# A change to a kernel

A Trainium2 kernel in raw Bass. Each change is traced through the code before it is run; then its result is given, and at the end why.

## The inputs

The reference program's inputs, by name, type and shape:

~~~text
x: float32 [64, 32, 512]
ctx_1024: float32 [64, 257, 512]
mask_Bx1x1xS2_fk0: float32 [64, 1, 1, 257]
L0_xattn_Wq: float32 [512, 512]
L0_xattn_bq: float32 [512]
L0_xattn_Wk: float32 [512, 512]
L0_xattn_bk: float32 [512]
L0_xattn_Wv: float32 [512, 512]
L0_xattn_bv: float32 [512]
L0_xattn_Wo: float32 [512, 512]
L0_xattn_bo: float32 [512]
L0_attn_in_proj_w: float32 [512, 2048]
L0_attn_conv_w: float32 [1024, 1, 4]
L0_attn_conv_b: float32 [1024]
L0_attn_x_proj_w: float32 [1024, 33]
L0_attn_dt_w: float32 [1024]
L0_attn_dt_b: float32 [1024]
L0_attn_A_log: float32 [1024, 16]
L0_attn_D: float32 [1024]
L0_attn_out_proj_w: float32 [1024, 512]
L0_ffn_w1: float32 [2048, 512]
L0_ffn_b1: float32 [2048]
L0_ffn_w2: float32 [512, 2048]
L0_ffn_b2: float32 [512]
~~~

## The kernel

This version passes the check below. Parts that the changes do not touch are left out, as marked.

~~~python
from contextlib import ExitStack
import concourse.bass as bass
import numpy as np
from concourse import mybir
P = 128
ALU = mybir.AluOpType
ACT = mybir.ActivationFunctionType
AX = mybir.AxisListType
F32 = mybir.dt.float32
BF16 = mybir.dt.bfloat16
B, S, D = 64, 32, 512
KEYS = 257
H, DEPTH = 16, 32
DI, NS, TAPS = 1024, 16, 4
FF = 2048
DC, IC, FC = D // P, DI // P, FF // P
BT = P // S
NT = B // BT
HC = P // DEPTH
KF = 2 * P
# ... lines 21 to 27 left out
def wait(engine, semaphore, value):
    if isinstance(value, int) and value <= 0:
        return
    engine.wait_ge(semaphore, value)
def perceiver_kernel(nc, x, ctx_kv, mask, Wq, bq, Wk, bk, Wv, bv, Wo, bo, Win, conv_w, conv_b, Wx,
# ... lines 33 to 40 left out
    w1q_dram = nc.dram_tensor("w1q_dram", [FF, D], BF16, kind="Internal").ap()
    w2q_dram = nc.dram_tensor("w2q_dram", [D, FF], BF16, kind="Internal").ap()
    with ExitStack() as ctx:
        def sem(name):
            return ctx.enter_context(nc.semaphore(name))
        bank = [ctx.enter_context(nc.psum_tensor(f"bank{i}", [P, 512], F32)) for i in range(8)]
        def keep(name, shape, dt=F32):
            return ctx.enter_context(nc.sbuf_tensor(name, shape, dt))
        idf = keep("idf", [P, P])
# ... lines 50 to 84 left out
        xD = sb("xD", [P, IC, P])
# ... lines 86 to 88 left out
        ctx_sb = sb("ctx_sb", [P, 2, D])
# ... lines 90 to 114 left out
        wstage = [staging.enter_context(nc.sbuf_tensor("wstage0", [P, WORDS], F32))]
        staging.enter_context(nc.sbuf_tensor("between", [P, (before_rows - before_mamba) // 4 - WORDS], F32))
        wstage.append(staging.enter_context(nc.sbuf_tensor("wstage1", [P, WORDS], F32)))
# ... lines 118 to 124 left out
        w1qT = sc("w1qT", [P, DC, FF], BF16)
# ... lines 126 to 137 left out
        def state(i):
            return hb[:, (i + 1) % 2]
        w1q = h_sb[:, 2:4, :].rearrange("p a b -> p (a b)").bitcast(BF16).rearrange("p (i d) -> p i d", d=D)
        w2q = h_sb[:, 0:2, :].rearrange("p a b -> p (a b)").bitcast(BF16).rearrange("p (j f) -> p j f", f=FF)
# ... lines 142 to 170 left out
        ctx_loaded = sem("ctx_loaded")
        mask_loaded = sem("mask_loaded")
        mask_scaled = sem("mask_scaled")
        ctxT_psum = sem("ctxT_psum")
        ctxT_copied = sem("ctxT_copied")
        k_psum = sem("k_psum")
        k_copied = sem("k_copied")
        v_psum = sem("v_psum")
        v_copied = sem("v_copied")
# ... lines 180 to 195 left out
        xnT_copied = sem("xnT_copied")
# ... lines 197 to 224 left out
        y_step = sem("y_step")
        tail_fed = sem("tail_fed")
# ... lines 227 to 232 stand in the diff
        out_psum = sem("out_psum")
        x2_ready = sem("x2_ready")
# ... lines 235 to 240 left out
        wf_loaded = [sem(f"wf_loaded{i}") for i in range(4)]
        w_max = sem("w_max")
# ... lines 243 to 249 stand in the diff
        rows_copied = sem("rows_copied")
        wT_psum = sem("wT_psum")
# ... lines 252 to 270 left out
        CHAIN = [(0, 0), (0, 1), (0, 2)]
        for c in range(1, IC):
# ... lines 273 to 285 stand in the diff
        LAST, PREV = NT - 1, NT - 2
        def item(t, c):
            return c - 5 if t == PREV else c + 3
        def tail(part):
            part.x1_write(LAST)
# ... lines 291 to 313 stand in the diff
            part.sum_states(PREV, 6)
            part.rows_load(LAST, 0)
            part.scan(PREV, 7)
            part.mamba_steps(LAST)
            part.mamba_softplus(LAST)
            part.weigh(PREV, 7)
            part.gate(PREV, 6)
            part.rows_load(LAST, 1)
            part.mamba_gate(LAST, 0)
            part.gate_kept(PREV)
# ... lines 324 to 326 left out
            part.sum_states(PREV, 7)
            part.feed(LAST, 0)
            part.decays(LAST, ((1, 0), (1, 1)))
            part.gate_silu(LAST)
            part.gate(PREV, 7)
# ... lines 332 to 334 left out
            part.mamba_out(PREV)
            for c in range(1, IC):
# ... lines 337 to 352 stand in the diff
                if c > 1:
                    part.out_part(LAST, c - 1)
                if c == 2:
                    part.out_transpose(PREV, 0)
# ... lines 357 to 365 left out
            part.out_max(LAST)
            part.top_spread()
            part.out_transpose(LAST, 0)
# ... lines 369 to 382 stand in the diff
            part.keys_copy(0, 0)
            part.keys_copy(0, 1)
# ... lines 385 to 388 left out
            def interval(ta, tm, to, more):
                here, front, back = ta is not None, tm is not None, to is not None
                for b in range(BT):
                    following = here and (b < BT - 1 or more)
                    g = ta * BT + b if here else None
                    keys = DC * (g + 2) if following else 0
                    def place(name):
                        if back:
                            part.decays(to, FINISH_DECAYS.get((b, name), ()))
                            part.scans(to, FINISH.get((b, name), ()))
                        if front:
                            part.decays(tm, BEGIN_DECAYS.get((b, name), ()))
                            part.scans(tm, BEGIN.get((b, name), ()))
                        if not front and not back:
# ... lines 403 to 414 stand in the diff
                            part.load_context(g + 2)
                    if b == 0 and here and more:
                        part.load_x(ta + 1)
                    if b == 1 and front:
                        part.dt_row(tm, keys)
                    if b == 1 and here and more:
# ... lines 421 to 430 stand in the diff
                        place("a")
                    place("m")
                    if b == 1 and front:
                        part.rows_load(tm, 0)
                        part.mamba_steps(tm)
                    if b == 2 and here and more:
                        part.ln_q_rows(ta + 1)
                    if b == 3 and here and more:
                        part.q_product(ta + 1)
# ... lines 440 to 466 stand in the diff
                    if b == 1 and front:
                        part.mamba_softplus(tm)
                        part.mamba_gate(tm, keys)
                        part.mamba_dt(tm)
                    place("b")
                    if b > 0 and here:
# ... lines 473 to 478 stand in the diff
                    if b == 3 and back:
                        part.out_rows(to)
                    if b == 3 and front:
                        part.mamba_skip(tm)
# ... lines 483 to 489 stand in the diff
                        part.mamba_conv(tm)
                    place("c")
                    if b == 3 and back:
                        part.out_max(to)
                    if b == 1 and back:
                        part.mamba_gated(to)
                    if b == 1 and front:
                        part.mamba_u(tm)
                    if here:
                        part.weigh_values(g, ta, b)
                    if b == 0 and here and not front:
                        part.last_values()
                    if b == 0 and front:
                        part.mamba_silu(tm)
                    if b == 2 and here and not front:
                        part.bias_table()
                    place("w")
                    if b == 1 and back:
                        part.mamba_out(to)
# ... lines 509 to 521 stand in the diff
                    place("e")
                    if b == 3 and front:
                        part.mamba_keep(tm)
                    if b == 3 and back:
                        part.out_transpose(to, keys)
                    if b == 3 and here:
                        part.wo_product(ta, keys)
# ... lines 529 to 532 left out
                interval(t, t - 1, t - 2, True)
            interval(NT - 1, NT - 2, NT - 3, False)
            tail(part)
# ... lines 536 to 547 stand in the diff
            def group_keys(self): pass
            def last_values(self): pass
            def ln_q(self, t): pass
# ... lines 551 to 560 left out
            def normalise(self, g): pass
# ... lines 562 to 565 left out
            def mamba_norm(self, t): pass
            def mamba_rows(self, t): pass
            def mamba_turn(self, t, keys): pass
            def mamba_transpose(self, t, keys): pass
# ... lines 570 to 576 left out
            def mamba_bcd(self, t, keys): pass
# ... lines 578 to 585 left out
            def decays(self, t, halves): pass
# ... lines 587 to 604 left out
            def out_max(self, t): pass
            def out_transpose(self, t, keys): pass
# ... lines 607 to 609 left out
            return zs_last if t == LAST else zs[:]
        def tile_rows(t):
            return bass.ds(t * P, P)
# ... lines 613 to 621 stand in the diff
                return w[0][FF // 2 * i:FF // 2 * (i + 1), :].rearrange("(i p) d -> p i d", p=P)
            return w[1][D // 2 * (i - 2):D // 2 * (i - 1), :].rearrange("(j p) f -> p j f", p=P)
        def weight_rows(tile, i):
# ... lines 625 to 637 left out
        def _(sp):
            sp.dma_start(idf[:], ident_f).then_inc(ident_loaded, 16)
            sp.dma_start(ln_out[0:B, :], ctx_kv[:, KEYS - 1, :]).then_inc(last_rows, 16)
            class Loads(Part):
                def load_context(self, g):
                    wait(sp, ctxT_psum, 2 * g)
                    sp.dma_start(ctx_sb[:], ctx_kv[g, 0:KF, :].rearrange("(h p) d -> p h d", p=P)
                                 ).then_inc(ctx_loaded, 16)
# ... lines 646 to 675 left out
                def mamba_bcd(self, t, keys):
                    for i in range(2):
                        wait(sp, bc_loaded[i], 16 * t)
                    sp.wait_ge(bcd_copied, t + 1)
                    sp.dma_start(bcd_dram, bcd[:]).then_inc(bcd_stored, 16)
                    sp.wait_ge(bcd_stored, 16 * (t + 1))
                    apart(sp)
                def rows_load(self, t, i):
                    if isinstance(t, int) and t == LAST:
                        if i == 0:
                            sp.wait_ge(tail_fed, item(PREV, IC - 1))
                        else:
                            sp.wait_ge(tail_weighed, 2 * item(PREV, IC - 1) + 2)
# ... lines 689 to 701 left out
                def weights_prepare(self, b, name):
# ... lines 703 to 706 left out
                    if b == BT - 1 and name == "e":
                        store_weight_piece(3)
                def ffn_prefetch(self):
# ... lines 710 to 722 stand in the diff
            def load_weight_piece(i):
                wait(sp, w_quantised, 2 * (i - 1))
                sp.dma_start(weight_rows(wstage[i % 2][:], i), weight_piece((w1, w2), i)).then_inc(wf_loaded[i], 16)
            def store_weight_piece(i):
                sp.wait_ge(w_quantised, 2 * (i + 1))
                sp.dma_start(weight_piece((w1q_dram, w2q_dram), i), weight_rows(hb_words, i)).then_inc(wq_stored[i], 16)
# ... lines 729 to 759 left out
            sp.wait_ge(h_psum, NT * P // TB * FC)
# ... lines 761 to 774 left out
        def _(pe):
            pe.wait_ge(ident_loaded, 16)
            pe.wait_ge(last_rows, 16)
            for c in range(DC):
                last = pe.transpose(bank[7][:, c * B:(c + 1) * B], ln_out[0:B, c * P:(c + 1) * P], idf[0:B, 0:B])
            last.then_inc(lastT_psum, 1)
            def spread(out, column):
                return pe.matmul(out, column.broadcast_to([P, P]), idf[:], start=True, stop=True)
            class Products(Part):
# ... lines 784 to 802 stand in the diff
                        for c in range(DC):
                            last = pe.matmul(bank[5][:, m * B:(m + 1) * B], wv_sb[:, c, m * P:(m + 1) * P], hb[:, 0, c, 0:B],
                                             start=(c == 0), stop=(c == DC - 1))
                    last.then_inc(last_psum, 1)
                def kv_keys(self, g, b, ta, tm, to, more):
# ... lines 808 to 811 left out
                    for j in range(2):
                        if b == 0 and j == 0 and to is not None:
                            wait(pe, xn3T_copied, to)
                        if b == 0 and j == 1:
                            wait(pe, x1_ready, ta)
                        if b == 1 and j == 0 and tm is not None:
                            pe.wait_ge(bcd_copied, tm + 1)
                        if b == 1 and j == 1 and tm is not None:
                            pe.wait_ge(dtrow_copied, tm + 1)
                        if b == 2 and tm is not None:
                            pe.wait_ge(zs_ready, 2 * tm + j + 1)
                        if b == 3 and j == 1 and more:
                            pe.wait_ge(q_ready, ta + 2)
                        for m in (2 * j, 2 * j + 1):
                            for c in range(DC):
                                if m == 0:
                                    pe.wait_ge(ctxT_copied, DC * g + c + 1)
                                last = pe.matmul(bank[6 + j][:, (m % 2) * KF:(m % 2 + 1) * KF],
# ... lines 830 to 843 stand in the diff
                    pe.wait_ge(k_copied, DC * (g + 1))
                    if isinstance(g, int) and g == 0:
# ... lines 846 to 854 left out
                    for j in range(HC):
                        for m in range(DC):
                            rows = slice(m * DEPTH, (m + 1) * DEPTH)
# ... lines 858 to 867 left out
                def weigh_values(self, g, t, b):
                    pe.wait_ge(v_copied, 2 * (g + 1))
# ... lines 870 to 882 left out
                def wo_product(self, t, keys):
                    pe.wait_ge(o_copied, HC * BT * (t + 1))
                    wait(pe, k_copied, keys)
# ... lines 886 to 888 left out
                def q_transpose(self, t):
                    pe.wait_ge(ln_done[0], t + 1)
                    pe.wait_ge(v_copied, 1 if isinstance(t, int) and t == 0 else 2 * BT * t - 1)
# ... lines 892 to 894 left out
                def q_product(self, t):
# ... lines 896 to 900 left out
                    pe.wait_ge(xnT_copied, t + 1)
# ... lines 902 to 906 left out
                def mamba_turn(self, t, keys):
                    if isinstance(t, int) and t == 0:
                        pe.wait_ge(w_loaded, 16 * OTHER_DMAS)
                    pe.wait_ge(ln_done[1], t + 1)
                    wait(pe, scored, keys - DC)
                    if not (isinstance(t, int) and t < 2):
                        pe.wait_ge(xn3T_copied, t - 1)
                    for c in range(DC):
                        last = pe.transpose(bank[5][:, c * P:(c + 1) * P], ln_out[:, c * P:(c + 1) * P], idf[:])
                    last.then_inc(xn2T_psum, 1)
# ... lines 917 to 923 left out
                def mamba_in(self, t, keys):
                    wait(pe, k_copied, keys - DC // 2)
                    pe.wait_ge(xn2T_copied, t + 1)
                    self.in_product(0)
                    wait(pe, k_copied, keys)
                    wait(pe, x1_ready, t + 1)
                    self.in_product(1)
                def mamba_gate(self, t, keys):
                    wait(pe, k_copied, keys - DC // 2)
                    pe.wait_ge(bcd_copied, t + 1)
                    self.in_product(2)
                    wait(pe, k_copied, keys)
# ... lines 936 to 938 left out
                def mamba_bcd(self, t, keys):
                    pe.wait_ge(xs_ready, t + 1)
                    wait(pe, k_copied, keys)
                    pe.wait_ge(xpad_ready, 2 * (t + 1))
                    for c in range(IC):
                        last = pe.matmul(bank[6][0:2 * NS + 1, 0:P], wx_sb[:, c, :], xs[:, c, :],
                                         start=(c == 0), stop=(c == IC - 1))
                    last.then_inc(bcd_psum, 1)
                def dt_row(self, t, keys):
                    pe.wait_ge(bcd_copied, t + 1)
                    wait(pe, k_copied, keys - DC if not isinstance(keys, int) or keys else 0)
# ... lines 950 to 956 left out
                def weights_transpose(self, pieces):
                    for n in pieces:
                        pe.wait_ge(wq_loaded[n // FC], 16)
                        if n == 0:
                            pe.wait_ge(x1_ready, NT)
# ... lines 962 to 980 stand in the diff
                    pe.wait_ge(tail_gated, item(t, c) + 1)
                    last = pe.matmul(bank[5][:], gates(t)[:, c, :], wout_sb[:, c, :], start=(c == 0), stop=(c == IC - 1))
                    if c == IC - 1:
                        last.then_inc(out_psum, 1)
                def out_transpose(self, t, keys):
                    pe.wait_ge(ln_done[2], t + 1)
                    wait(pe, k_copied, keys)
                    pe.wait_ge(zs_ready, 2 * NT if isinstance(t, int) and t == NT - 1 else 2 * (t + 2))
                    for c in range(DC):
                        last = pe.transpose(bank[6][:, c * P:(c + 1) * P], ln_out[:, c * P:(c + 1) * P], idf[:])
# ... lines 991 to 993 left out
            with pe.Fori(0, NT * P // TB) as i:
                for f in range(FC):
                    pe.wait_ge(h_ready, FC * i + f + 1)
# ... lines 997 to 1027 left out
        def _(act):
            act.wait_ge(setup_pool, 2)
            class Functions(Part):
                def weights_transpose(self, pieces):
                    act.wait_ge(x1_ready, NT)
                    for n in pieces:
                        act.wait_ge(wT_psum, n + 1)
                        act.copy(wT_out(n), wT_in(n)).then_inc(wT_copied, 1)
                def kv_transpose(self, g, rows):
                    wait(act, k_psum, 2 * g)
                    wait(act, v_psum, 2 * g)
                    if isinstance(g, int) and g == 0:
                        act.wait_ge(lastT_negated, 1)
                    for c in range(DC):
                        if c % 2 == 0:
                            act.wait_ge(ctxT_psum, 2 * g + c // 2 + 1)
                        act.activation(ctxT[:, c, :], bank[c // 2][:, (c % 2) * KF:(c % 2 + 1) * KF], ACT.Identity,
                                       bias=lastT[:, c, bass.ds(g, 1)]).then_inc(ctxT_copied, 1)
# ... lines 1046 to 1049 left out
                def keys_copy(self, g, j):
                    if isinstance(g, int) and g == 0 and j == 0:
                        act.wait_ge(bqkv_loaded, 16 * BQKV_DMAS)
                    wait(act, qk_psum, DC * g)
                    act.wait_ge(k_psum, 2 * g + j + 1)
                    for m in (2 * j, 2 * j + 1):
                        act.activation(KT[:, m, 0:KF], bank[6 + j][:, (m % 2) * KF:(m % 2 + 1) * KF],
                                       ACT.Identity, bias=bqkv[:, 1, m:m + 1]).then_inc(k_copied, 1)
                def values_copy(self, g, h):
                    wait(act, o_psum, g)
                    act.wait_ge(v_psum, 2 * g + h + 1)
                    act.copy(V[:, h, :], bank[h][:]).then_inc(v_copied, 1)
# ... lines 1062 to 1064 left out
                def q_transpose(self, t):
                    act.wait_ge(xnT_psum, t + 1)
                    wait(act, q_psum, t)
                    act.copy(xnT[:].rearrange("p c q -> p (c q)"), bank[0][:]).then_inc(xnT_copied, 1)
# ... lines 1069 to 1091 left out
                def q_spread(self, t):
                    act.wait_ge(q_psum, t + 1)
                    wait(act, qk_psum, DC * BT * t)
# ... lines 1095 to 1098 left out
                def normalise(self, g):
                    act.wait_ge(recip_done, g + 1)
                    for m in range(DC):
                        act.mul(Pr[:, m, 0:KF], Pr[:, m, 0:KF], soft[:, 2, m:m + 1]).then_inc(p_ready, 1)
                def weigh_values(self, g, t, b):
# ... lines 1104 to 1106 left out
                    for j in range(HC):
                        rows = slice(j * DEPTH, (j + 1) * DEPTH)
# ... lines 1109 to 1116 left out
                def mamba_transpose(self, t, keys):
                    if isinstance(t, int) and t == 0:
                        act.wait_ge(w_loaded, 16 * OTHER_DMAS)
                    act.wait_ge(xn2T_psum, t + 1)
                    wait(act, in_psum, 4 * t)
                    act.copy(xn2T[:].rearrange("p c q -> p (c q)"), bank[5][:]).then_inc(xn2T_copied, 1)
# ... lines 1123 to 1128 left out
                def mamba_taps(self, t, q):
# ... lines 1130 to 1135 left out
                    for c in range(4 * q, 4 * q + 4):
                        act.activation(xs[:, c, :].rearrange("p (b s) -> p b s", s=S),
                                       xpad[:, c * BT:(c + 1) * BT, TAPS - 1:], ACT.Identity,
                                       scale=convw[:, c, TAPS - 1:TAPS], bias=chan[:, 0, c:c + 1]
                                       ).then_inc(tap_done, 1)
# ... lines 1141 to 1146 stand in the diff
                    wait(act, bcd_stored, 16 * t)
                    wait(act, dtrow_psum, t)
                    act.copy(bcd[:], bank[6][0:2 * NS + 1, 0:P]).then_inc(bcd_copied, 1)
                def dt_row(self, t, keys):
                    act.wait_ge(dtrow_psum, t + 1)
                    wait(act, dt_step, 10 * t)
                    act.copy(BC[:, 2 * NS, :], bank[7][:, 0:P]).then_inc(dtrow_copied, 1)
# ... lines 1154 to 1176 left out
                def decays(self, t, halves):
                    first = isinstance(t, int) and t == 0
                    for c, half in halves:
                        if half == 0:
                            act.wait_ge(dt_step, 10 * t + (9 if c < IC // 2 else 10))
                            if isinstance(t, int) and t == LAST:
                                act.wait_ge(tail_scanned, item(t, c) - 2)
                            elif c >= 2:
                                act.wait_ge(scan_step, 4 * IC * t + DONE[c - 2, 1])
                            elif not first:
                                act.wait_ge(scan_step, 4 * IC * (t - 1) + DONE[IC - 2 + c, 1])
                        for n in range(NS // 2 * half, NS // 2 * (half + 1)):
                            last = act.activation(
                                dA[:, c % 2, n * BT:(n + 1) * BT, 1:],
                                dt[:, c, :].rearrange("p (b s) -> p b s", s=S)[:, :, 1:],
                                ACT.Exp, scale=A_sb[:, c, n:n + 1])
                        if half == 1:
                            last.then_inc(dA_ready, 1)
# ... lines 1195 to 1205 left out
            with act.Fori(0, NT * P // TB) as i:
                for f in range(FC):
                    act.wait_ge(h_psum, FC * i + f + 1)
# ... lines 1209 to 1211 left out
            act.wait_ge(h_ready, 8 + FC * (NT * P // TB))
# ... lines 1213 to 1224 left out
        def _(pool):
# ... lines 1226 to 1228 left out
            def rstd(i, t):
# ... lines 1230 to 1232 left out
                pool.tensor_scalar(stats[:, i, 8:9], stats[:, i, 7:8], LN_EPS, None, ALU.add).then_inc(ln_rstd[i], 1)
# ... lines 1234 to 1239 left out
            class Side(Part):
# ... lines 1241 to 1247 left out
                def residual(self, t):
# ... lines 1249 to 1252 left out
                    else:
                        pool.wait_ge(bias_loaded, 16 * BT * (t + 1))
                        apart(pool)
                        pool.tensor_tensor(xbo[:], x_sb[:], bo_sb[:], ALU.add).then_inc(xbo_ready, 1)
                def mamba_norm(self, t):
                    rstd(1, t)
# ... lines 1259 to 1272 left out
                def out_rstd(self, t):
# ... lines 1274 to 1277 left out
                    pool.tensor_scalar(xmax[:, 1:2], stats[:, 2, 11:12], stats[:, 2, 9:10], stats[:, 2, 10:11],
                                       ALU.mult, ALU.add).then_inc(max_step, 1)
# ... lines 1280 to 1289 left out
            with pool.Fori(0, NT // 4) as i:
                for q in range(4):
                    pool.wait_ge(x2_loaded[q], 16 * (i + 1))
                    pool.tensor_tensor(x2r[:, q, :], x2r[:, q, :], brow, ALU.add).then_inc(xb_ready, 1)
        @block.vector
        def _(dve):
# ... lines 1296 to 1301 left out
            def layernorm_statistics(i, t, rows):
                dve.bn_stats(stats[:, i, 0:6], rows).then_inc(ln_stat[i], 1)
# ... lines 1304 to 1312 left out
            class Elementwise(Part):
# ... lines 1314 to 1330 left out
                def weights_scale(self, i):
# ... lines 1332 to 1336 left out
                    rows = weight_rows(wstage[i % 2][:], i)
                    for k in range(n):
                        at = n * (i % 2) + k
                        dve.tensor_scalar(rows[:, k, :], rows[:, k, :], fs[:, row + 1, at:at + 1], ROUND,
                                          ALU.mult, ALU.add).then_inc(w_scaled, 1)
                def weights_round(self, i, half):
                    if half == 0:
                        dve.wait_ge(w_scaled, (FC // 2, FC, FC + DC // 2, FC + DC)[i])
                        if i > 0:
                            dve.wait_ge(wq_stored[i - 1], 16)
# ... lines 1347 to 1354 left out
                def ln_q_rows(self, t):
                    if isinstance(t, int) and t == 0:
                        dve.wait_ge(bqkv_loaded, 16 * BQKV_DMAS)
                        dve.tensor_copy(KT[:, :, KF:KEYS], bqkv[:, 1, :].unsqueeze(2)).then_inc(kcol_ready, 1)
# ... lines 1359 to 1368 left out
                def last_values(self):
                    dve.wait_ge(last_psum, 1)
                    dve.tensor_tensor(last_vT, bank[5][:, 0:DC * B].rearrange("p (m b) -> p m b", b=B),
                                      bqkv[:, 2, :].unsqueeze(2).broadcast_to([P, DC, B]), ALU.add).then_inc(last_vT_ready, 1)
                def score_pass(self, g, m):
                    dve.wait_ge(qk_psum, DC * g + m + 1)
                    apart(dve)
                    dve.tensor_tensor_reduce(Pr[:, m, :], bank[2 + m][:, 0:KEYS], maskn[:], 1.0, HIGHEST,
                                             ALU.add, ALU.min, soft[:, 0, m:m + 1]).then_inc(scored, 1)
# ... lines 1378 to 1386 left out
                def x1_write(self, t):
# ... lines 1388 to 1391 left out
                    if isinstance(t, int) and t == 0:
                        dve.tensor_tensor(x1[:], bank[7][:], xbo[:], ALU.add).then_inc(x1_part, 1)
                        dve.wait_ge(x1_part, 1)
                        dve.wait_ge(bias_loaded, 16 * BT)
                        dve.tensor_tensor(x1[:], x1[:], bo_sb[:], ALU.add).then_inc(x1_ready, 1)
                    else:
                        dve.tensor_tensor(x1[:], bank[7][:], xbo[:], ALU.add).then_inc(x1_ready, 1)
                def bias_table(self):
                    dve.wait_ge(bias_psum, 1)
                    dve.wait_ge(early_loaded, 16 * EARLY_DMAS)
                    dve.tensor_tensor(bias_rows, bank[5][0:B, :], bo_sb[0:B, :], ALU.add).then_inc(bias_ready, 1)
                def mamba_norm(self, t):
                    dve.wait_ge(x1_ready, t + 1)
                    if isinstance(t, int) and t == 0:
                        dve.wait_ge(bias_stored, 16)
                        dve.wait_ge(w_loaded, 16 * OTHER_DMAS)
                    layernorm_statistics(1, t, x1[:])
                def mamba_conv(self, t):
                    dve.wait_ge(xpad_zeroed, t + 1)
                    for half in range(2):
                        for k in range(1, TAPS):
                            for c in range(4 * half, 4 * half + 4):
                                acc = xs[:, c, :].rearrange("p (b s) -> p b s", s=S)
                                src = xpad[:, c * BT:(c + 1) * BT, TAPS - 1 - k:TAPS - 1 - k + S]
# ... lines 1416 to 1420 left out
                                dve.scalar_tensor_tensor(acc, src, tap, acc, ALU.mult, ALU.add).then_inc(conv_done, 1)
                def mamba_steps(self, t):
                    dve.wait_ge(dtrow_copied, t + 1)
                    wait(dve, dA_ready, IC * t)
                    for c in range(IC):
                        dve.tensor_scalar(dt[:, c, :], BC[:, 2 * NS, :], chan[:, 1, c:c + 1], chan[:, 2, c:c + 1],
                                          ALU.mult, ALU.add).then_inc(dt_step, 1)
                def mamba_dt(self, t):
                    for i, half in enumerate((slice(0, IC // 2), slice(IC // 2, IC))):
                        dve.wait_ge(dt_act, 4 * t + 3 + i)
                        dve.scalar_tensor_tensor(dt[:, half, :], dt[:, half, :], 0.0, soft_tmp[:, half, :],
                                                 ALU.max, ALU.add).then_inc(dt_step, 1)
                def mamba_u(self, t):
                    if isinstance(t, int) and t == LAST:
                        dve.wait_ge(tail_kept, 2)
                        dve.wait_ge(tail_fed, item(PREV, IC - 1))
# ... lines 1437 to 1456 left out
                def scans(self, t, steps):
                    for k in steps:
# ... lines 1459 to 1461 left out
                        if op == 0:
                            if c == 0:
                                dve.wait_ge(u_ready, 2 * (t + 1))
                                dve.wait_ge(bc_loaded[0], 16 * (t + 1))
                                if isinstance(t, int) and t == 0:
                                    dve.wait_ge(wq_stored[3], 16)
# ... lines 1468 to 1488 left out
                def multiply(self, t, c):
# ... lines 1490 to 1495 left out
                    wait(dve, tail_summed, i - 1)
                    dve.tensor_tensor(state(i), u[:, c, :].unsqueeze(1).broadcast_to([P, NS, P]), BC[:, 0:NS, :],
                                      ALU.mult).then_inc(tail_fed, 1)
                def scan(self, t, c):
# ... lines 1500 to 1503 left out
                    dve.tensor_tensor_scan(flat, dA[:, c % 2].rearrange("p n s -> p (n s)"), flat, 0.0,
                                           ALU.mult, ALU.add).then_inc(tail_scanned, 1)
                def weigh(self, t, c):
# ... lines 1507 to 1513 left out
                    for n in range(2):
                        half = slice(NS // 2 * n, NS // 2 * (n + 1))
# ... lines 1516 to 1521 stand in the diff
                    dve.tensor_tensor(u[:, 0:5, :], u[:, 0:5, :], xD[:, 0:5, :], ALU.add).then_inc(tail_kept, 1)
                    dve.wait_ge(tail_kept, 1)
                    dve.wait_ge(zs_ready, 2 * (t + 1))
                    dve.tensor_tensor(zs[:, 0:5, :], u[:, 0:5, :], zs[:, 0:5, :], ALU.mult).then_inc(tail_kept, 1)
                def gate(self, t, c):
                    i = item(t, c)
                    dve.wait_ge(tail_summed, i + 1)
                    dve.wait_ge(zs_ready, 2 * (t + 1))
                    dve.tensor_tensor(gates(t)[:, c, :], bank[i % 2][:, 0:P], gates(t)[:, c, :], ALU.mult).then_inc(tail_gated, 1)
                    if t == PREV and c == IC - 1:
# ... lines 1532 to 1534 left out
                def mamba_gated(self, t):
                    dve.wait_ge(scan_step, 4 * IC * (t + 1))
                    dve.wait_ge(xsD_ready, t + 1)
                    dve.tensor_tensor(u[:], u[:], xD[:], ALU.add).then_inc(y_step, 1)
# ... lines 1539 to 1551 left out
                def out_max(self, t):
                    dve.wait_ge(max_step, 2 * t + 1)
                    dve.tensor_tensor(xmax[:, 0:1], xmax[:, 0:1], xmax[:, 1:2], ALU.max).then_inc(max_step, 1)
# ... lines 1555 to 1576 left out
            def block_maxima(i):
                for f in range(FC):
                    dve.wait_ge(h_ready, 8 + FC * i + f + 1)
# ... lines 1580 to 1585 left out
            dve.wait_ge(h_maxed, FC * (NT * P // TB))
# ... lines 1587 to 1599 left out
            dve.tensor_scalar(b2_col, b2_col, ROUND, ROUND, ALU.add, ALU.subtract).then_inc(bias_cols, 1)
# ... lines 1601 to 1606 left out
            def result_rows(j, q, stored):
# ... lines 1608 to 1613 left out
                dve.tensor_tensor(orow[:, r, :], orow[:, r, :], x2r[:, q, :], ALU.add).then_inc(o_ready, 1)
# ... lines 1615 to 1657 left out
~~~

## The check

Each version is built for the chip and then run in the instruction-level simulator with its race detector on. The run must end, and the outputs must be finite and agree with the reference within bounds. A version can fail by a data race, a semaphore race, a deadlock, NaN or inf, wrong values, a read of memory that it has not written, or a refusal by the build. The simulator fills memory that was never written with NaN and refuses most reads of bytes that still belong to an earlier tile. The race detector takes semaphore waits and drains, with what follows from them, as order. Queue order serves between TensorE's matmuls and transposes, except in the row-tile case below; on another engine it does not order a compute instruction's write after an earlier compute instruction's read, whatever the distance. It also counts as data races, when nothing orders them, two engines on one PSUM bank and 32-partition quadrant, reads included; two matmuls from different row tiles of one tiling mode into one bank and quadrant; and two Pool instructions in which different Q7 cores both read or both write the same 16 partitions, the cores being counted from each operand's start partition. A wait on an engine's compute instruction covers its earlier compute instructions. Most reads of SBUF or PSUM bytes last written under another tensor's name are refused, padding included.

## Change 1, to the kernel above

~~~diff
--- before.py
+++ after.py
@@ -227,6 +227,7 @@
         tail_scanned = sem("tail_scanned")
         tail_weighed = sem("tail_weighed")
         tail_summed = sem("tail_summed")
+        tail_folded = sem("tail_folded")
         tail_kept = sem("tail_kept")
         tail_gated = sem("tail_gated")
         y_ready = sem("y_ready")
@@ -243,7 +244,7 @@
         w_scaled = sem("w_scaled")
         w_quantised = sem("w_quantised")
         wq_stored = [sem(f"wq_stored{i}") for i in range(4)]
-        wq_loaded = [sem("w1q_loaded"), sem("w2q_loaded")]
+        wq_loaded = [sem("w2q_loaded"), sem("w1q_loaded")]
         fstep = sem("fstep")
         top_psum = sem("top_psum")
         rows_psum = sem("rows_psum")
@@ -273,13 +274,13 @@
             CHAIN += [(c, 0), (c, 1), (c, 2), (c - 1, 3)]
         CHAIN.append((IC - 1, 3))
         DONE = {step: k + 1 for k, step in enumerate(CHAIN)}
-        FINISH = {(0, "a"): range(21, 22), (0, "b"): range(22, 25), (0, "c"): range(25, 28),
+        FINISH = {(0, "a"): range(21, 22), (0, "b"): range(22, 26), (0, "c"): range(26, 28),
                   (1, "a"): range(28, 29), (1, "t"): range(29, 31), (1, "p"): range(31, 32)}
         BEGIN = {(1, "w"): range(0, 1), (1, "d"): range(1, 3), (1, "e"): range(3, 4), (2, "a"): range(4, 5),
                  (2, "b"): range(5, 7), (2, "c"): range(7, 9), (2, "d"): range(9, 11), (2, "e"): range(11, 12),
                  (3, "a"): range(12, 13), (3, "b"): range(13, 15), (3, "c"): range(15, 17), (3, "d"): range(17, 19),
                  (3, "e"): range(19, 21)}
-        FINISH_DECAYS = {(0, "n"): ((6, 1),), (0, "t"): ((7, 0), (7, 1))}
+        FINISH_DECAYS = {(0, "s"): ((6, 1),), (0, "n"): ((7, 0),), (0, "h"): ((7, 1),)}
         BEGIN_DECAYS = {(1, "b"): ((0, 0),), (1, "p"): ((0, 1),), (1, "c"): ((1, 0),), (1, "w"): ((1, 1),),
                         (2, "m"): ((2, 0),), (2, "n"): ((2, 1),), (2, "p"): ((3, 0),), (2, "w"): ((3, 1),),
                         (3, "m"): ((4, 0),), (3, "n"): ((4, 1),), (3, "p"): ((5, 0),), (3, "w"): ((5, 1), (6, 0))}
@@ -291,23 +292,27 @@
             part.mamba_norm(LAST)
             part.weights_load()
             part.kept_sum(PREV)
-            part.decays(PREV, ((6, 1), (7, 0)))
+            part.decays(PREV, ((6, 1),))
+            part.weights_transpose(range(0, 5))
             part.mamba_rows(LAST)
             part.mamba_turn(LAST, 0)
             part.mamba_transpose(LAST, 0)
             part.mamba_in(LAST, 0)
             part.weigh(PREV, 5)
             part.sum_states(PREV, 5)
-            part.decays(PREV, ((7, 1),))
+            part.decays(PREV, ((7, 0),))
             part.feed(PREV, 6)
             part.mamba_pad(LAST, 0)
             part.mamba_taps(LAST, 0)
             part.mamba_pad(LAST, 1)
             part.mamba_taps(LAST, 1)
             part.weigh(PREV, 6)
+            part.decays(PREV, ((7, 1),))
+            part.weights_transpose(range(5, 8))
             part.mamba_conv(LAST)
             part.gate(PREV, 5)
             part.mamba_silu(LAST)
+            part.mamba_table(LAST)
             part.mamba_bcd(LAST, 0)
             part.dt_row(LAST, 0)
             part.multiply(PREV, 7)
@@ -337,16 +342,17 @@
                 part.feed(LAST, c)
                 if c + 1 < IC:
                     part.decays(LAST, ((c + 1, 0), (c + 1, 1)))
-                for n in range(6 * (c - 2), min(2 * FC, 6 * (c - 1)), 3) if c > 1 else ():
-                    part.weights_transpose(range(n, min(2 * FC, n + 3)))
+                if c > 1:
+                    part.weights_transpose(range(4 * c, 4 * (c + 1)))
                 if c == 2:
                     part.out_sum(PREV)
                     part.out_norm(PREV)
                     part.out_rstd(PREV)
                     part.out_rows(PREV)
-                    part.out_max(PREV)
                 part.gate(LAST, c - 1)
                 part.weigh(LAST, c)
+                if c == 2:
+                    part.out_max(PREV)
                 part.sum_states(LAST, c)
                 if c == 2:
                     part.out_part(LAST, 0)
@@ -369,14 +375,16 @@
         def schedule(part, engine):
             part.load_context(0)
             part.load_x(0)
+            part.kv_turn(0, 0, 0)
+            part.kv_turn(0, 0, 1)
             part.kv_transpose(0, 0)
             part.load_context(1)
             part.ln_q(0)
             part.ln_q_rstd(0)
             part.group_keys()
-            part.kv_values(0, 0)
+            part.kv_values(0, 0, range(DC))
             part.values_copy(0, 0)
-            part.kv_values(0, 1)
+            part.kv_values(0, 1, range(DC))
             part.values_copy(0, 1)
             part.ln_q_rows(0)
             part.kv_keys(0, None, None, None, None, False)
@@ -403,12 +411,22 @@
                             part.weights_prepare(b, name)
                     if b == 0 and front:
                         part.x1_write(tm)
-                        part.mamba_norm(tm)
                     if b == 0 and here:
                         part.load_bias(ta)
                         part.residual(ta)
+                    if following and 0 < b < BT - 1:
+                        part.kv_turn(g + 1, 0, 0)
                     if here:
                         part.scores(g, ta, b, to)
+                    if b == 0 and front:
+                        part.mamba_norm(tm)
+                    if b == 1 and front:
+                        part.mamba_bcd(tm, keys - DC)
+                    if following and 0 < b < BT - 1:
+                        part.kv_turn(g + 1, 0, 1)
+                    elif following:
+                        part.kv_turn(g + 1, ta + 2 if b == BT - 1 else 0, 0)
+                        part.kv_turn(g + 1, 0, 1)
                     if following:
                         part.kv_transpose(g + 1, ta + 2 if b == BT - 1 else 0)
                         if not isinstance(g, int) or g + 2 < B:
@@ -421,10 +439,14 @@
                         part.ln_q(ta + 1)
                     if b == 2 and here and more:
                         part.ln_q_rstd(ta + 1)
+                    if b == 3 and here and not more:
+                        part.weights_first()
                     if b == 3 and back:
                         part.out_rstd(to)
                     if b > 0:
                         place("a")
+                    else:
+                        place("s")
                     if here:
                         part.softmax(g)
                     if b == 0:
@@ -440,27 +462,30 @@
                         part.q_spread(ta + 1)
                     if following:
                         part.kv_keys(g + 1, b, ta, tm, to, more)
+                    if following:
+                        part.keys_copy(g + 1, 0)
+                    if following and b == 0:
+                        part.kv_values(g + 1, 0, range(0, 2))
+                    if here:
+                        part.normalise(g)
+                    if b > 0:
+                        place("n")
                     if b == 0 and front:
                         part.mamba_rows(tm)
-                        part.mamba_turn(tm, keys)
-                    if following and b == 0:
-                        part.kv_values(g + 1, 0)
-                    if following and b > 0:
-                        part.keys_copy(g + 1, 0)
-                    if here:
-                        part.normalise(g)
-                    if b == 0 and front:
-                        part.mamba_transpose(tm, keys)
-                    if following and b == 0:
-                        part.keys_copy(g + 1, 0)
-                    place("n")
                     if following:
                         part.keys_copy(g + 1, 1)
+                    if b == 0 and front:
+                        part.mamba_turn(tm, keys)
+                        part.mamba_transpose(tm, keys)
+                    if b == 0:
+                        place("n")
                     place("k")
                     if b == 0 and here:
                         part.transpose_p(g)
                     if b == 0 and front:
                         part.mamba_in(tm, keys)
+                    if following and b == 0:
+                        part.kv_values(g + 1, 0, range(2, DC))
                     place("t")
                     if b == 0 and front:
                         part.mamba_pad(tm, 0)
@@ -473,6 +498,8 @@
                         part.transpose_p(g)
                     if b == 0 and front:
                         part.mamba_taps(tm, 0)
+                    place("h")
+                    if b == 0 and front:
                         part.mamba_pad(tm, 1)
                         part.mamba_taps(tm, 1)
                     place("p")
@@ -483,7 +510,7 @@
                     if b == 1 and front:
                         part.rows_load(tm, 1)
                     if following and b > 0:
-                        part.kv_values(g + 1, 0)
+                        part.kv_values(g + 1, 0, range(DC))
                     if following:
                         part.values_copy(g + 1, 0)
                     if b == 0 and front:
@@ -509,13 +536,13 @@
                     if b == 1 and front:
                         part.gate_silu(tm)
                     if following:
-                        part.kv_values(g + 1, 1)
+                        part.kv_values(g + 1, 1, range(DC))
                         part.values_copy(g + 1, 1)
+                    if b == 0 and front:
+                        part.mamba_table(tm)
                     if b == 2 and here and more:
                         part.q_transpose(ta + 1)
                     place("d")
-                    if b == 0 and front:
-                        part.mamba_bcd(tm, keys)
                     if b == 1 and back:
                         part.out_sum(to)
                         part.out_norm(to)
@@ -536,12 +563,15 @@
         class Part:
             def load_context(self, g): pass
             def weights_prepare(self, b, name): pass
+            def weights_first(self): pass
             def weights_load(self): pass
             def weights_transpose(self, pieces): pass
+            def kv_turn(self, g, rows, i): pass
             def kv_transpose(self, g, rows): pass
+            def mamba_table(self, t): pass
             def kv_keys(self, g, b, ta, tm, to, more): pass
             def keys_copy(self, g, j): pass
-            def kv_values(self, g, h): pass
+            def kv_values(self, g, h, chunks): pass
             def values_copy(self, g, h): pass
             def load_x(self, t): pass
             def load_rest(self): pass
@@ -613,9 +643,9 @@
         def wT_in(n):
             return bank[2 + n % 3][:, 0:256].bitcast(BF16).rearrange("p (k q) -> p k q", k=4)
         def wT_out(n):
-            if n < FC:
-                return w1qT[:, :, n * P:(n + 1) * P]
-            j, q = (n - FC) // 4, (n - FC) % 4
+            if n >= FC:
+                return w1qT[:, :, (n - FC) * P:(n - FC + 1) * P]
+            j, q = n // 4, n % 4
             return w2qT[:, 4 * q:4 * (q + 1), j * P:(j + 1) * P]
         def weight_piece(w, i):
             if i < 2:
@@ -710,13 +740,17 @@
                     sp.wait_ge(xn3_stored, 16 * (NT - 1))
                     sp.wait_ge(tail_scanned, item(LAST, IC - 1))
                     sp.dma_start(xblk[:], xn3_dram[:, :, 0:TB]).then_inc(xb_loaded, 16)
+                def weights_first(self):
+                    sp.wait_ge(k_psum, 2 * B)
+                    for i in (2, 3):
+                        sp.wait_ge(wq_stored[i], 16)
+                    sp.dma_start(w2q, w2q_dram.rearrange("(j p) f -> p j f", p=P)).then_inc(wq_loaded[0], 16)
                 def weights_load(self):
                     sp.wait_ge(wo_psum, NT)
                     sp.wait_ge(x1_ready, NT)
-                    for i in range(4):
+                    for i in range(2):
                         sp.wait_ge(wq_stored[i], 16)
-                    sp.dma_start(w1q, w1q_dram.rearrange("(i p) d -> p i d", p=P)).then_inc(wq_loaded[0], 16)
-                    sp.dma_start(w2q, w2q_dram.rearrange("(j p) f -> p j f", p=P)).then_inc(wq_loaded[1], 16)
+                    sp.dma_start(w1q, w1q_dram.rearrange("(i p) d -> p i d", p=P)).then_inc(wq_loaded[1], 16)
                     with nc.allow_non_contiguous_dma(reason="small vectors, once"):
                         sp.dma_start(fs[:, 0, :], b1.rearrange("(i p) -> p i", p=P)).then_inc(b1_loaded, 16)
                         sp.dma_start(b2_col, b2.rearrange("(j p) -> p j", p=P)).then_inc(b1_loaded, 16)
@@ -784,19 +818,18 @@
                 def top_spread(self):
                     pe.wait_ge(max_step, 2 * NT)
                     spread(bank[0][:, 0:P], xmax[:, 0:1]).then_inc(top_psum, 1)
-                def kv_transpose(self, g, rows):
-                    pe.wait_ge(ctx_loaded, 16 * (g + 1))
-                    for i in range(2):
-                        if i == 0:
-                            wait(pe, v_copied, 2 * g - 1 if not isinstance(g, int) or g else 0)
-                            wait(pe, xnT_copied, 1 if isinstance(g, int) and g == 1 else rows)
-                        else:
-                            wait(pe, v_copied, 2 * g)
-                        for c in (2 * i, 2 * i + 1):
-                            for h in range(2):
-                                at = (c % 2) * KF + h * P
-                                last = pe.transpose(bank[i][:, at:at + P], ctx_sb[:, h, c * P:(c + 1) * P], idf[:])
-                        last.then_inc(ctxT_psum, 1)
+                def kv_turn(self, g, rows, i):
+                    if i == 0:
+                        pe.wait_ge(ctx_loaded, 16 * (g + 1))
+                        wait(pe, v_copied, 2 * g - 1 if not isinstance(g, int) or g else 0)
+                        wait(pe, xnT_copied, 1 if isinstance(g, int) and g == 1 else rows)
+                    else:
+                        wait(pe, v_copied, 2 * g)
+                    for c in (2 * i, 2 * i + 1):
+                        for h in range(2):
+                            at = (c % 2) * KF + h * P
+                            last = pe.transpose(bank[i][:, at:at + P], ctx_sb[:, h, c * P:(c + 1) * P], idf[:])
+                    last.then_inc(ctxT_psum, 1)
                 def last_values(self):
                     pe.wait_ge(scored, DC)
                     for m in range(DC):
@@ -830,14 +863,15 @@
                                                  wk_sb[:, c, m * P:(m + 1) * P], ctxT[:, c, :],
                                                  start=(c == 0), stop=(c == DC - 1))
                         last.then_inc(k_psum, 1)
-                def kv_values(self, g, h):
+                def kv_values(self, g, h, chunks):
                     if isinstance(g, int) and g == 0:
                         pe.wait_ge(wv_loaded, 16)
                     pe.wait_ge(ctxT_copied, DC * (g + 1))
-                    for c in range(DC):
+                    for c in chunks:
                         last = pe.matmul(bank[h][:], ctxT[:, c, h * P:(h + 1) * P], wv_sb[:, c, :],
                                          start=(c == 0), stop=(c == DC - 1))
-                    last.then_inc(v_psum, 1)
+                    if DC - 1 in chunks:
+                        last.then_inc(v_psum, 1)
                 def scores(self, g, t, b, to):
                     if b == 0:
                         pe.wait_ge(q_ready, t + 1)
@@ -962,19 +996,26 @@
                         if n >= 3:
                             pe.wait_ge(wT_copied, n - 2)
                         for k in range(4):
-                            src = (w1q[:, n, k * P:(k + 1) * P] if n < FC
-                                   else w2q[:, (n - FC) // 4, (4 * ((n - FC) % 4) + k) * P:(4 * ((n - FC) % 4) + k + 1) * P])
+                            src = (w2q[:, n // 4, (4 * (n % 4) + k) * P:(4 * (n % 4) + k + 1) * P] if n < FC
+                                   else w1q[:, n - FC, k * P:(k + 1) * P])
                             last = pe.transpose(bank[2 + n % 3][:, 64 * k:64 * (k + 1)].bitcast(BF16), src, idb[:])
                         last.then_inc(wT_psum, 1)
                 def sum_states(self, t, c):
                     i = item(t, c)
+                    folded = t == LAST and c == IC - 1
                     wait(pe, tail_gated, i - 1)
-                    for n in range(NS):
-                        if n % (NS // 2) == 0:
-                            pe.wait_ge(tail_weighed, 2 * i + 1 + n // (NS // 2))
-                        pe.matmul(bank[i % 2][:, 0:P], idf[:], state(i)[:, n, :], start=(n == 0), stop=False)
                     pe.wait_ge(xsD_ready, t + 1)
-                    pe.matmul(bank[i % 2][:, 0:P], idf[:], xD[:, c, :], start=False, stop=True).then_inc(tail_summed, 1)
+                    pe.matmul(bank[i % 2][:, 0:P], idf[:], xD[:, c, :], start=True, stop=False)
+                    states = NS // 2 + 2 if folded else NS
+                    for n in range(states):
+                        if n == 0:
+                            pe.wait_ge(tail_weighed, 2 * i + 1)
+                        if n == NS // 2 and folded:
+                            pe.wait_ge(tail_folded, 2)
+                        elif n == NS // 2:
+                            pe.wait_ge(tail_weighed, 2 * i + 2)
+                        last = pe.matmul(bank[i % 2][:, 0:P], idf[:], state(i)[:, n, :], start=False, stop=(n == states - 1))
+                    last.then_inc(tail_summed, 1)
                 def out_part(self, t, c):
                     if c == 0:
                         pe.wait_ge(x2_ready, t)
@@ -1141,6 +1182,7 @@
                 def mamba_silu(self, t):
                     act.wait_ge(conv_done, (TAPS - 1) * IC * (t + 1))
                     act.activation(xs[:], xs[:], ACT.Silu).then_inc(xs_ready, 1)
+                def mamba_table(self, t):
                     act.preload_act_table_set("natural_log_exp_and_others")
                 def mamba_bcd(self, t, keys):
                     act.wait_ge(bcd_psum, t + 1)
@@ -1516,6 +1558,12 @@
                         dve.tensor_tensor(state(i)[:, half, :], state(i)[:, half, :],
                                           BC[:, NS + NS // 2 * n:NS + NS // 2 * (n + 1), :], ALU.mult
                                           ).then_inc(tail_weighed, 1)
+                    if t == LAST and c == IC - 1:
+                        dve.wait_ge(tail_weighed, 2 * i + 2)
+                        for k, n in enumerate((4, 2)):
+                            wait(dve, tail_folded, k)
+                            dve.tensor_tensor(state(i)[:, 8:8 + n, :], state(i)[:, 8:8 + n, :],
+                                              state(i)[:, 8 + n:8 + 2 * n, :], ALU.add).then_inc(tail_folded, 1)
                 def gate_kept(self, t):
                     dve.wait_ge(scan_step, 4 * IC * t + DONE[5, 1] + 1)
                     dve.wait_ge(xsD_ready, t + 1)
~~~

### Trace

1. Hunks in order.
   - `tail_folded` is a new semaphore.
   - The `wq_loaded` names are swapped.
   - FINISH and FINISH_DECAYS are regrouped with new places "s" and "h".
   - The tail reorders `decays(PREV, ...)`, `weights_transpose` (banks 2 to 4) and `mamba_table`, and `out_max(PREV)` moves later.
   - `kv_turn` splits the PE half of `kv_transpose` (banks 0 and 1).
   - `kv_values` takes `chunks`.
   - `mamba_bcd` moves from b=0 to b=1 (bank 6), and `mamba_norm` moves behind `scores`.
   - `weights_first` loads w2q early into `h_sb[:, 0:2, :]`.
   - `wT_out` and the transpose sources swap w1 and w2.
   - `sum_states` puts the xD matmul first and folds the last item; `weigh` gains the folds on VectorE.

2. Piece coverage. Formerly c = 2..7 covered 0..31. Now the ranges are 0..4, 5..7, then 4c..4c+3: c=2 gives 8..11 and c=7 gives 28..31. Each n appears once, in order, so `wT_psum` ends at 32 and the `n + 1` waits match. For n<16 the source is `w2q[:, n // 4, ...]` and the wait is `wq_loaded[0]`, now raised by the w2q load. For n≥16 it is `w1q[:, n - FC, ...]` with `wq_loaded[1]`. `wT_out` swaps equally: n=5 gives j=1, q=1, output w2qT[:, 4:8, P:2P], source row block 1, column blocks 4..7. Consistent.

3. Does the early transpose deadlock PE against ACT? PE n=3 waits `wT_copied` 1 and n=4 waits 2. ACT performs the copies right after `decays(PREV, ((6, 1),))`, which has half 1 and so no wait. SP has issued w2q in the last interval. Both engines wait `x1_ready` NT, which `x1_write(LAST)` raises first. Pieces 5..7 follow the taps on ACT, and the PE matmuls for those precede. No cycle.

4. Is the w2q load free of earlier readers? w2q takes 16 KiB per partition, the first two rows of `h_sb`. The layout lines are left out. The wait `sp.wait_ge(k_psum, 2 * B)` covers every earlier PE instruction, so `q_product(NT-1)` and the last `kv_keys` are finished. wq and wk at [P, 4, 512] fp32 are 8 KiB each, which agrees with 16 KiB being released there, while w1q still waits `wo_psum`. The last K product is issued in b=2 and the SP wait sits in b=3, so it is reachable. DRAM order: `wq_stored[2]` and `[3]` cover w2q_dram, and `weights_load` keeps 0 and 1 for w1q_dram. The destination bytes under w2qT are also unprinted; ACT's `x1_ready` wait remains, and the first w2qT write is now earlier than before. That stays a residual doubt.

5. `kv_turn`. At b=1 or 2 half 0 precedes `scores`, waiting `ctx_loaded` 16(g+2), `v_copied` 2(g+1)-1; half 1 waits 2(g+1). These are the former waits with g+1. `xnT_copied` for g==1 arises at b=0, and at b=3 `ta + 2` is still passed. The V copy of half 0 stands earlier in ACT's queue and needs only `o_psum` g. Context loads: SP's load of g+2 waits `ctxT_psum` 2(g+2), both halves of g+1. It holds.

6. `kv_values` split at b=0: chunks 0, 1 start bank 0; then `mamba_turn` (bank 5), `transpose_p` and `mamba_in`; then chunks 2, 3 with start False and stop at c=3. Could a foreign start clear bank 0's bits? The Trainium skill's PSUM page confines the clear to the bank and quadrants written. Formerly bank 0 already held finished values across `transpose_p` and `mamba_in` until `values_copy`, so neither can write there without destroying them. `v_psum` rises only when `DC - 1 in chunks`, once per half.

7. PE then waits for `xn2T_copied` and `k_copied` keys in `mamba_in`. ACT now runs keys_copy 0, normalise, `mamba_rows`, keys_copy 1, `mamba_transpose`; none waits for the rest of V. ACT's `mamba_rows` comes after score_pass and softmax, with `mamba_norm` issued before. No circle appears.

8. `mamba_bcd(tm, keys - DC)` at b=1: keys = DC(g+2), minus DC is DC(g+1), the value the b=0 call used. PE also waits `xpad_ready` 2(t+1), so the reader of bank 6's in-product is done. The next writer of bank 6, `kv_keys` at b=1 j=0, waits `bcd_copied, tm + 1`. `dt_row`, `rows_load` and `mamba_gate` all stand later in b=1. b=1 always has `following` in the intervals with a front, so keys is nonzero. SP's later `load_context(g + 2)` is delayed, but bcd needs only context already loaded.

9. Decays. CHAIN index 20 is (5,1), 24 is (6,1), 27 is (7,0), 28 is (7,1). BEGIN reaches 20, so `DONE[5, 1]` = 21 is met before (7,0) at (0,"n"). (6,1) at "s" precedes step 24 at (0,"b"); (7,1) at "h" precedes step 28 at (1,"a"). FINISH still covers 21..31 without gap. In the tail (7,1) precedes `scan(PREV, 7)`. `place` also forwards "s" and "h" to `weights_prepare`, whose name tests are mostly left out.

10. Table preload: Silu at b=0 "w" region, preload before "d"; the first Exp afterwards is b=1's softmax. In the tail the preload directly follows `mamba_silu`. Closed.

11. `sum_states`: the xD matmul now starts before `tail_weighed`. Is bank i%2 free? For i≥2, `tail_gated` i-1 proves that gate i-2, the same bank's reader, finished. For i=0 and 1, PE has waited `v_copied` 2B in `weigh_values`. `xsD_ready` t+1 still precedes the xD read. The stop falls on the final n, and `tail_summed` rises there, covering the xD read.

12. Fold: i = 10, parity 1. `dve.wait_ge(tail_weighed, 22)`. k=0: states 8..11 += 12..15; k=1 waits 1: 8..9 += 10..11. PE sums n = 0..9 with `tail_folded` 2 before n=8; n 0..7 are not written by the folds. 10 terms equal the 16. Operands are all SBUF, fp32 accumulation remains.

13. `out_max(PREV)` waits `max_step` 2·PREV+1, raised by Pool's `out_rstd` issued before it; LAST's pair comes after.

14. Weighing: the printed lines order every new access. The riskiest is the early w2q DMA into `h_sb[:, 0:2, :]` with the early w2qT writes, closed as far as shown by `k_psum` 2B and `x1_ready` NT; hidden overlays leave a possible race. The forecast is a pass.

Verdict before the run: it passes the check (chance of passing: 77 in 100).

### Result

The version passed the check. It also gave the right result on a Trainium2 chip.

## Why change 1 passed

A near version deadlocked:

~~~text
DeadlockException: Deadlock detected!
simulate(): machine quiescent with 17 timeline(s) still parked — deadlock:
  core 0 I-1180: parked on SemWait { wait: SyncWait { sync_type: semaphore, id: 131, ant_name: Some("k_copied"), wait_mode: sem_ge_imm, wait_value: Some(28), wait_reg: None }, receive_overhead_ns: 12 }
  core 0 I-141: parked on SemWait { wait: SyncWait { sync_type: semaphore, id: 172, ant_name: Some("bcd_copied"), wait_mode: sem_ge_imm, wait_value: Some(1), wait_reg: None }, receive_overhead_ns: 0 }
[cut]
~~~

From that version to this one:

~~~diff
--- before.py
+++ after.py
@@ -422,5 +422,5 @@
                         part.mamba_norm(tm)
                     if b == 1 and front:
-                        part.mamba_bcd(tm, keys)
+                        part.mamba_bcd(tm, keys - DC)
                     if following and 0 < b < BT - 1:
                         part.kv_turn(g + 1, 0, 1)
~~~

The move of `mamba_bcd` from `b == 0` to `b == 1` could most easily have broken the schedule. `keys = DC * (g + 2)` grows with b, and the call now stands ahead of `kv_keys(g + 1, ...)` in the same b.

The line that keeps it right is `part.mamba_bcd(tm, keys - DC)`. In the first interval with a front, ta = 1, tm = 0 and b = 1, so g = 5 and keys = 28. PE then waits for `k_copied` 24, which is groups 0 to 5. Group 5's keys were copied at b = 0, so bank 6 is free of them. The old call at b = 0 (g = 4) also passed 24.

The near version passed `keys`, and its message shows `k_copied` parked at 28. That value needs group 6's `keys_copy`, which needs `k_psum` from `kv_keys(6, ...)`. PE issues `kv_keys(6, ...)` only after the blocked bcd product, so PE waits on its own later work. The second parked wait, `bcd_copied` at 1, is a consequence: ACT's bcd copy waits for `bcd_psum`. It is likely SP's `sp.wait_ge(bcd_copied, t + 1)`, but the message names no engine.

The deciding rule comes from the code: a wait must not need an increment that depends on later instructions of the same queue. The message confirms it.

The trace in hindsight. The forecast was right. No step's conclusion is false, but some details are loose. Step 5 says the V copy "needs only `o_psum` g", yet `values_copy` also waits for `v_psum` 2g + 1, which PE raises earlier in its queue. Step 12's "parity 1" fits only the state buffer, `hb[:, (i + 1) % 2]`; item 10's PSUM bank is `bank[0]`. Step 8 decided it: "minus DC is DC(g+1), the value the b=0 call used" recounts to 24 at g = 5 and 24 at g = 4. It checked the value but did not spell out the circle that 28 would close, and step 14 ranked the w2q load as riskiest instead.

Step 4 guessed from sizes which weights `h_sb[:, 0:2, :]` overlays, and left the w2qT bytes open. Step 9 left `weights_prepare` under "s" and "h" open. Step 10 rested on the left-out softmax lines. The pass settles the first three doubts for the simulator's checks, and the chip run gave the right result.

To carry over. When a call whose semaphore target is computed from the loop position moves to another sub-step, recompute the target there. Check that its last increment does not depend on an instruction issued later on the waiting engine's own queue.
